# A change to a kernel

A Trainium2 kernel in Tile. Each change is traced through the code before it is run; then its result is given, and at the end why.

## The inputs

From the reference program:

~~~python
kernel_name = 'mk_metaformer_d2_conv_nchw256_5c52e0'
~~~

The reference program's inputs, by name, type and shape:

~~~text
x: float32 [4, 256, 32, 32]
L0_conv_qkv_w: float32 [512, 256]
L0_conv_qkv_b: float32 [512]
L0_conv_proj_w: float32 [256, 256]
L0_conv_proj_b: float32 [256]
L0_conv_pe_w: float32 [256, 1, 3, 3]
L0_conv_pe_b: float32 [256]
L0_conv_g1_w: float32 [128, 256]
L0_conv_g1_b: float32 [128]
L0_conv_g2_w: float32 [1, 128]
L0_conv_g2_b: float32 [1]
L0_ffn_router_w: float32 [8, 256]
L0_ffn_w1: float32 [8, 256, 256]
L0_ffn_b1: float32 [8, 256]
L0_ffn_w2: float32 [8, 256, 256]
L0_ffn_b2: float32 [8, 256]
L1_conv_A_log: float32 [256, 16]
L1_conv_D: float32 [256]
L1_conv_W_delta: float32 [256, 256]
L1_conv_b_delta: float32 [256]
L1_conv_W_B: float32 [256, 16]
L1_conv_W_C: float32 [256, 16]
L1_ffn_Wr: float32 [256, 8]
L1_ffn_br: float32 [8]
L1_ffn_ln_g: float32 [8, 256]
L1_ffn_ln_b: float32 [8, 256]
L1_ffn_W1: float32 [8, 256, 1024]
L1_ffn_b1: float32 [8, 1024]
L1_ffn_W2: float32 [8, 1024, 256]
L1_ffn_b2: float32 [8, 256]
~~~

## The kernel

This version passes the check below. Parts that the changes do not touch are left out, as marked.

~~~python
import math
from contextlib import ExitStack
import concourse.bass as bass
import concourse.tile as tile
from concourse import mybir
from concourse.bass import ts
from concourse.masks import make_identity
from concourse._compat import with_exitstack
F32 = mybir.dt.float32
F16 = mybir.dt.float16
BF16 = mybir.dt.bfloat16
I32 = mybir.dt.int32
AF = mybir.ActivationFunctionType
ALU = mybir.AluOpType
AX = mybir.AxisListType
PSUM = bass.MemoryType.PSUM
P = 128
B = 4
C = 256
CT = C // P
HW = 32
L = HW * HW
NT = L // P
NTA = B * NT
HALF = 512
NHALF = L // HALF
NH = 8
KD = 16
HD = 32
E = 8
HID = 1024
# ... lines 32 to 37 stand in the diff
WIN = 7
WIDE = 256.0
BIG = 2.0 ** 14
@with_exitstack
def metaformer(ctx: ExitStack, tc: tile.TileContext, t: dict, out: bass.AP):
    nc = tc.nc
    cons = ctx.enter_context(tc.tile_pool(name="cons", bufs=1))
    ident = cons.tile([P, P], F32, tag="ident", name="ident")
    make_identity(nc, ident)
    mean_w = cons.tile([P, P], F32, tag="mean_w", name="mean_w")
    nc.vector.memset(mean_w, 1.0 / C)
    ones_row = cons.tile([1, P], F32, tag="ones_row", name="ones_row")
    nc.vector.memset(ones_row, 1.0)
    first = cons.tile([P, E], F32, tag="first", name="first")
    nc.gpsimd.iota(first, [[-1, E]], base=E, channel_multiplier=0,
                   allow_small_or_imprecise_dtypes=True)
    x = [cons.tile([P, CT, L], F32, tag=f"x{b}", name=f"x{b}") for b in range(B)]
    def image(b):
        return t["x"][b].rearrange("(c p) n -> p c n", p=P)
    def load(pool, name, shape, src=None, eng=None):
        w = pool.tile(shape, F32, tag=name, name=name)
        (eng or nc.scalar).dma_start(w, t[name] if src is None else src)
        return w
    def load_rows(pool, name, cols):
        return load(pool, name, [P, CT, cols], t[name].rearrange("(c p) o -> p c o", p=P))
    def layer_norm(dst, src, eps, pool, psum, tag):
        sq = pool.tile([P, CT, L], F32, tag="ln_sq", name="ln_sq")
        for h in range(NHALF):
            cols = ts(h, HALF)
            mean = psum.tile([P, HALF], F32, tag=tag, name="ln_mean")
            for c in range(CT):
                nc.tensor.matmul(mean, mean_w, src[:, c, cols], start=(c == 0), stop=(c == CT - 1))
            for c in range(CT):
                nc.vector.tensor_tensor(dst[:, c, cols], src[:, c, cols], mean, ALU.subtract)
                nc.scalar.activation(sq[:, c, cols], dst[:, c, cols], AF.Square)
        var = psum.tile([P, NT], F32, tag=tag, name="ln_var")
        for n in range(NT):
            for c in range(CT):
                nc.tensor.matmul(var[:, n : n + 1], sq[:, c, ts(n, P)], mean_w[:, 0:1],
                                 start=(c == 0), stop=(c == CT - 1))
        ve = pool.tile([P, NT], F32, tag="ln_ve", name="ln_ve")
        nc.vector.tensor_scalar(ve, var, eps, None, ALU.add)
        sd = pool.tile([P, NT], F32, tag="ln_sd", name="ln_sd")
        nc.scalar.activation(sd, ve, AF.Sqrt)
        r0 = pool.tile([P, NT], F32, tag="ln_r0", name="ln_r0")
        nc.vector.reciprocal(r0, sd)
        rr = pool.tile([P, NT], F32, tag="ln_rr", name="ln_rr")
        nc.vector.tensor_tensor(rr, r0, r0, ALU.mult)
        nc.vector.tensor_tensor(rr, rr, ve, ALU.mult)
        nc.vector.tensor_scalar(rr, rr, -0.5, 1.5, ALU.mult, ALU.add)
        rs = pool.tile([P, NT], F32, tag="ln_rs", name="ln_rs")
        nc.vector.tensor_tensor(rs, r0, rr, ALU.mult)
        for h in range(NHALF):
            rb = psum.tile([P, HALF], F32, tag=tag, name="ln_rb")
            for i in range(HALF // P):
                n = h * (HALF // P) + i
                nc.tensor.matmul(rb[:, ts(i, P)], rs[:, n : n + 1].to_broadcast([P, P]), ident,
# ... lines 95 to 101 stand in the diff
            return pool.tile([P, NTA], F32, tag=name, name=name)
        def wide(a):
            return a.unsqueeze(2).to_broadcast([P, NTA, E])
        prob, red = t3("tk_prob"), t2("tk_red")
        nc.vector.tensor_reduce(red, lg, AX.X, ALU.max)
        nc.vector.tensor_tensor(prob, lg, wide(red), ALU.subtract)
        nc.scalar.activation(prob, prob, AF.Exp)
# ... lines 109 to 115 stand in the diff
            nc.vector.tensor_tensor(score, src, wide(value), ALU.is_equal)
            nc.vector.tensor_tensor(score, score, order, ALU.mult)
            nc.vector.tensor_reduce(red, score, AX.X, ALU.max)
            nc.vector.tensor_tensor(onehot, score, wide(red), ALU.is_equal)
        m1, m2, hot1, hot2 = t2("tk_m1"), t2("tk_m2"), t3("tk_hot1"), t3("tk_hot2")
        best(prob, m1, hot1)
        nc.vector.scalar_tensor_tensor(rest, hot1, -2.0, prob, ALU.mult, ALU.add)
        best(rest, m2, hot2)
        tot = t2("tk_tot")
# ... lines 125 to 130 stand in the diff
        return comb
    def start_acc(acc, comb, b2, pool, psum, tag):
        for g in range(NTA // 4):
            ct_ps = psum.tile([E, 4, P], F32, tag=tag, name="ct_ps")
            for i in range(4):
                nc.tensor.transpose(ct_ps[:, i, :], comb[:, g * 4 + i, :], ident)
            ct = pool.tile([E, 4, P], F32, tag="ct", name="ct")
            nc.scalar.copy(ct, ct_ps)
            for i in range(4):
                y0 = psum.tile([P, C], F32, tag=tag, name="y0")
                nc.tensor.matmul(y0, ct[:, i, :], b2, start=True, stop=True)
                nc.scalar.copy(acc[:, g * 4 + i, :], y0)
    kf = cons.tile([P, 1], F32, tag="kf", name="kf")
    okc = cons.tile([P, 2 * B * NP, R], F32, tag="okc", name="okc")
    with ExitStack() as st:
        wp = st.enter_context(tc.tile_pool(name="a_w", bufs=1))
        wqk = load_rows(wp, "wqk", 4 * P)
        wv = load_rows(wp, "wv", C)
        wproj = load_rows(wp, "wproj", C)
        g1 = load_rows(wp, "g1", P)
        bqk = load(wp, "bqk", [P, 4])
        bv_row = load(wp, "bv_row", [1, C])
        bv_col = load(wp, "bv_col", [P, CT])
        bproj = load(wp, "bproj", [P, CT])
        pe_w = load(wp, "pe_w", [P, CT, 9])
        pe_b = load(wp, "pe_b", [P, CT])
        g1b = load(wp, "g1b", [P, 1])
        g2 = load(wp, "g2", [P, 1])
        g2b = load(wp, "g2b", [P, 1])
        diag = wp.tile([P, CT, 9, P], F32, tag="diag", name="diag")
        for c in range(CT):
            for k in range(9):
                nc.gpsimd.tensor_scalar(diag[:, c, k, :], ident, pe_w[:, c, k : k + 1], None, ALU.mult)
        nc.vector.tensor_scalar(bqk[:, 0:2], bqk[:, 0:2], QS, None, ALU.mult)
        drop = wp.tile([P, P], BF16, tag="drop", name="drop")
        nc.vector.tensor_scalar(drop, ident, -BIG * QS, None, ALU.mult)
# ... lines 167 to 174 left out
        ones = wp.tile([P, HD], F32, tag="ones", name="ones")
        nc.vector.memset(ones, 1.0)
# ... lines 177 to 180 left out
        nc.gpsimd.iota(idx, [[1, WIN + 1]], base=0, channel_multiplier=0,
                       allow_small_or_imprecise_dtypes=True)
        xn = x
        gsum = wp.tile([P, B * NHALF], F32, tag="gsum", name="gsum")
        with tc.tile_pool(name="a_ln", bufs=2) as lp, \
                tc.tile_pool(name="a_lnp", bufs=4, space=PSUM) as psl:
            for b in range(B):
                x_in = lp.tile([P, CT, L], F32, tag="x_in", name="x_in")
                nc.sync.dma_start(x_in, image(b))
                layer_norm(xn[b], x_in, 1e-6, lp, psl, "m")
                for h in range(NHALF):
                    gp = psl.tile([P, HALF], F32, tag="m", name="gp")
# ... lines 193 to 195 left out
                    gr = lp.tile([P, HALF], F32, tag="gr", name="gr")
                    nc.scalar.activation(gr, gp, AF.Relu, bias=g1b)
                    gq = psl.tile([P, HALF], F32, tag="m", name="gq")
                    nc.tensor.matmul(gq, g2.to_broadcast([P, P]), gr, start=True, stop=True)
                    gs = lp.tile([P, HALF], F32, tag="gs", name="gs")
                    i = b * NHALF + h
                    nc.scalar.activation(gs, gq, AF.Sigmoid, bias=g2b, accum_out=gsum[:, i : i + 1])
        def col(name, dt=F32):
            return wp.tile([P, 1], dt, tag=name, name=name)
        nc.vector.tensor_reduce(kf, gsum, AX.X, ALU.add)
        nc.vector.tensor_scalar(kf, kf, 1.0 / B, None, ALU.mult)
        ki, keep, over = col("ki", I32), col("keep"), col("over")
        nc.vector.tensor_copy(ki, kf)
        nc.vector.tensor_copy(keep, ki)
# ... lines 210 to 243 left out
        ends = wp.tile([P, 2, NP, R], F32, tag="ends", name="ends")
# ... lines 245 to 248 left out
        ps1 = st.enter_context(tc.tile_pool(name="a_ps1", bufs=1, space=PSUM))
        wk = st.enter_context(tc.tile_pool(name="a_work", bufs=1))
        p2 = st.enter_context(tc.tile_pool(name="a_p2", bufs=2))
# ... lines 252 to 256 left out
        class Image:
            def __init__(self, b):
# ... lines 259 to 261 left out
                for c in range(CT):
# ... lines 263 to 267 left out
                    nc.scalar.activation(self.vpad[:, c, 1 : HW + 1, 1 : HW + 1],
                                         vp.rearrange("p (r w) -> p r w", w=HW), AF.Identity,
                                         bias=bv_col[:, c : c + 1])
# ... lines 271 to 304 left out
        class Group:
            def __init__(self, b, g):
# ... lines 307 to 319 left out
                tp = wide_ps("ktp")
# ... lines 321 to 344 left out
                sd = p2.tile([P, NP, R], F32, tag="sd", name="sd")
# ... lines 346 to 350 left out
            def begin(self):
                mo, sd = self.mo, self.sd
                self.small = p2.tile([P, NP, R], F32, tag="small", name="small")
                nc.vector.tensor_scalar(self.small, mo[:, 1], 100.0 * QS * QS, None, ALU.is_le)
                br = p2.tile([P, NP, 2, 2, R], F32, tag="br", name="br")
# ... lines 356 to 363 left out
        class Batch:
# ... lines 365 to 371 left out
            def count(self, i, r):
                thr, u = self.cur[:, 0, r : r + 1], self.cur[:, 1, r : r + 1]
                if on_dve(i, r):
                    junk = p2.tile([P, L], BF16, tag="junk_v", name="junk_v", bufs=1)
                    nc.vector.tensor_scalar(junk, self.row(r), thr, None, ALU.is_lt, ALU.add, accum_out=u)
                else:
                    junk = p2.tile([P, L], BF16, tag="junk_a", name="junk_a", bufs=1)
# ... lines 379 to 398 left out
                pick = p2.tile([P, 2, R], I32, tag="pick", name="pick")
# ... lines 400 to 536 left out
    def attention_by_bits(st):
        wp = st.enter_context(tc.tile_pool(name="a_w", bufs=1))
        ps_s = st.enter_context(tc.tile_pool(name="a_ps_s", bufs=2, space=PSUM))
        ps1 = st.enter_context(tc.tile_pool(name="a_ps1", bufs=2, space=PSUM))
# ... lines 541 to 559 left out
        dram = st.enter_context(tc.tile_pool(name="b_dram", bufs=1, space=bass.MemoryType.DRAM))
# ... lines 561 to 564 left out
        p2 = st.enter_context(tc.tile_pool(name="a_p2", bufs=2))
        with tc.For_i(0, B, 1) as b:
# ... lines 567 to 587 left out
            for g in range(2):
# ... lines 589 to 597 left out
                for j in range(4):
# ... lines 599 to 614 left out
                    junk = p2.tile([P, L], F16, tag="junk", name="junk", bufs=1)
                    for n in range(NT):
                        nc.vector.tensor_scalar(junk, s[n], 0.0, None, ALU.is_ge, ALU.add,
                                                accum_out=cnt[:, n : n + 1])
# ... lines 619 to 621 left out
                    for bit in range(30, -1, -1):
                        nc.vector.scalar_tensor_tensor(cand, key, 1 << bit, flip,
                                                       ALU.bitwise_or, ALU.bitwise_xor)
                        for n in range(NT):
                            nc.vector.tensor_scalar(junk, s[n], candf[:, n : n + 1], None, ALU.is_ge, ALU.add,
                                                    accum_out=cnt[:, n : n + 1])
# ... lines 628 to 636 left out
                    for n in range(NT):
                        one = slice(n, n + 1)
# ... lines 639 to 642 left out
                        nc.vector.tensor_scalar(junk, s[n], kthf[:, one], None, ALU.is_gt, ALU.add,
                                                accum_out=gt[:, one])
# ... lines 645 to 650 left out
                        nc.vector.scalar_tensor_tensor(pr, pr, 1.0, rank, ALU.mult, ALU.mult,
                                                       accum_out=den[:, one])
                        pT = p2.tile([P, NT, P], F32, tag="pT", name="pT")
                        for h in range(NHALF):
                            tp = ps1.tile([P, 4, P], F32, tag="tp", name="tp")
# ... lines 656 to 666 left out
            for c in range(CT):
                for h in range(NHALF):
# ... lines 669 to 674 left out
                    for i in range(4):
                        nc.tensor.matmul(ap_[:, ts(i, P)], oT[:, h * 4 + i, ts(c, P)], ident,
                                         start=False, stop=(i == 3))
                    nc.scalar.activation(a[:, c, ts(h, HALF)], ap_, AF.Identity, bias=pe_b[:, c : c + 1])
            for c in range(CT):
                for h in range(NHALF):
# ... lines 681 to 684 left out
                    xs = xb[:, c, ts(h, HALF)]
                    nc.vector.scalar_tensor_tensor(xs, pp, bproj[:, c : c + 1], xs, ALU.add, ALU.add)
            nc.sync.dma_start(x_out[bass.ds(b, 1)].rearrange("o (c p) n -> p (o c) n", p=P), xb)
        for i in range(B):
            nc.sync.dma_start(x[i], x_out[i].rearrange("(c p) n -> p c n", p=P))
    bad = cons.tile([1, 1], I32, tag="bad", name="bad")
    with tc.tile_pool(name="g_ps", bufs=1, space=PSUM) as pool_p, tc.tile_pool(name="g_sb", bufs=1) as pool_s:
        fine = pool_s.tile([P, 1], F32, tag="fine", name="fine")
        nc.vector.tensor_reduce(fine, okc, AX.XY, ALU.min)
        tot = pool_p.tile([P, 1], F32, tag="tot", name="tot")
        nc.tensor.matmul(tot, mean_w, fine, start=True, stop=True)
        nc.vector.tensor_scalar(bad, tot[0:1], (P - 0.5) / C, None, ALU.is_lt)
    again = nc.values_load(bad[0:1, 0:1], min_val=0, max_val=1,
                           skip_runtime_bounds_check_because="a comparison gives 0 or 1")
    with tc.If(again > 0), ExitStack() as st:
        attention_by_bits(st)
    with ExitStack() as st:
        wp = st.enter_context(tc.tile_pool(name="m0_w", bufs=1))
        p2 = st.enter_context(tc.tile_pool(name="m0_p2", bufs=2))
        psl = st.enter_context(tc.tile_pool(name="m0_psl", bufs=1, space=PSUM))
        ps2 = st.enter_context(tc.tile_pool(name="m0_ps2", bufs=2, space=PSUM))
        ps3 = st.enter_context(tc.tile_pool(name="m0_ps3", bufs=3, space=PSUM))
        rw = load_rows(wp, "rw0", E)
        b1 = load(wp, "b1_0", [P, E, CT])
        b2 = load(wp, "b2_0", [E, C])
        w1 = wp.tile([P, E, CT, C], F32, tag="w1", name="w1")
        w2 = wp.tile([P, E, CT, C], F32, tag="w2", name="w2")
        for e in range(E):
            nc.sync.dma_start(w1[:, e], t["w1_0"][e].rearrange("(c p) f -> p c f", p=P))
            nc.sync.dma_start(w2[:, e], t["w2_0"][e].rearrange("(c p) f -> p c f", p=P))
        tn = [wp.tile([P, CT, L], F32, tag=f"tn{b}", name=f"tn{b}") for b in range(B)]
        lg = psl.tile([P, NTA, E], F32, tag="lg", name="lg")
        for b in range(B):
            layer_norm(tn[b], x[b], 1e-5, p2, ps2, "m")
            nc.gpsimd.tensor_tensor(x[b], x[b], tn[b], ALU.add)
            for n in range(NT):
                for c in range(CT):
                    nc.tensor.matmul(lg[:, b * NT + n, :], tn[b][:, c, ts(n, P)], rw[:, c, :],
                                     start=(c == 0), stop=(c == CT - 1))
        comb = top2(lg, wp)
        acc = wp.tile([P, NTA, C], F32, tag="acc", name="acc")
        start_acc(acc, comb, b2, p2, ps2, "m")
        for e in range(E):
            for b in range(B):
                for h in range(NHALF):
                    hid = p2.tile([P, CT, HALF], F32, tag="hid", name="hid", bufs=3)
                    for f in range(CT):
                        hp = ps3.tile([P, HALF], F32, tag="hp", name="hp")
                        for c in range(CT):
                            nc.tensor.matmul(hp, w1[:, e, c, ts(f, P)], tn[b][:, c, ts(h, HALF)],
                                             start=(c == 0), stop=(c == CT - 1))
                        nc.scalar.activation(hid[:, f, :], hp, AF.Gelu, bias=b1[:, e, f : f + 1])
                    for i in range(4):
                        n = b * NT + h * 4 + i
                        y = ps2.tile([P, C], F32, tag="y", name="y")
                        for f in range(CT):
                            nc.tensor.matmul(y, hid[:, f, ts(i, P)], w2[:, e, f, :],
                                             start=(f == 0), stop=(f == CT - 1))
                        nc.vector.scalar_tensor_tensor(acc[:, n, :], y, comb[:, n, e : e + 1], acc[:, n, :],
                                                       ALU.mult, ALU.add)
        for b in range(B):
            for c in range(CT):
                for h in range(NHALF):
                    tp = ps2.tile([P, 4, P], F32, tag="m", name="tp")
                    for i in range(4):
# ... lines 750 to 755 stand in the diff
        p2 = st.enter_context(tc.tile_pool(name="s_p2", bufs=2))
        dram = st.enter_context(tc.tile_pool(name="s_dram", bufs=2, space=bass.MemoryType.DRAM))
        ps_m = st.enter_context(tc.tile_pool(name="s_ps_m", bufs=2, space=PSUM))
        ps_h = st.enter_context(tc.tile_pool(name="s_ps_h", bufs=2, space=PSUM))
        ps_y = st.enter_context(tc.tile_pool(name="s_ps_y", bufs=1, space=PSUM))
        wd = load_rows(wp, "wd", C)
        wbc = load_rows(wp, "wbc", 2 * NS)
        bd = load(wp, "bd", [P, CT])
        dsk = load(wp, "dskip", [P, CT])
        am = load(wp, "a_log", [P, CT, NS])
        nc.scalar.activation(am, am, AF.Exp)
        nc.vector.tensor_scalar(am, am, -1.0, None, ALU.mult)
        def rows_flipped(a):
            return a.rearrange("p (r w) -> p r w", w=HW)[:, ::-1, :]
        def cols_flipped(a):
            return a.rearrange("p (r w) -> p w r", w=HW)[:, ::-1, :]
        def grid(a):
            return a.rearrange("p (r w) -> p r w", w=HW)
        class Prep:
            def __init__(self, b):
                self.b = b
                self.delta = p2.tile([P, CT, L], F32, tag="delta", name="delta")
                self.dx = p2.tile([P, CT, L], F32, tag="dx", name="dx")
                self.bc = dram.tile([2 * NS, L], F32, tag="bc_d", name="bc_d")
            def steps(self):
# ... lines 781 to 783 left out
                for h in range(NHALF):
                    cols = ts(h, HALF)
                    mean = ps_m.tile([P, HALF], F32, tag="m", name="ln_mean")
                    for c in range(CT):
                        nc.tensor.matmul(mean, mean_w, x[b][:, c, cols], start=(c == 0), stop=(c == CT - 1))
                    yield
                    for c in range(CT):
                        nc.vector.tensor_tensor(xm[:, c, cols], x[b][:, c, cols], mean, ALU.subtract)
                        nc.scalar.activation(sq[:, c, cols], xm[:, c, cols], AF.Square)
                yield
                var = ps_m.tile([P, NT], F32, tag="m", name="ln_var")
                for n in range(NT):
                    for c in range(CT):
                        nc.tensor.matmul(var[:, n : n + 1], sq[:, c, ts(n, P)], mean_w[:, 0:1],
                                         start=(c == 0), stop=(c == CT - 1))
                yield
                ve, sd, r0, rr, rs = (p1.tile([P, NT], F32, tag=f"ln_{i}", name=f"ln_{i}")
                                      for i in ("ve", "sd", "r0", "rr", "rs"))
                nc.vector.tensor_scalar(ve, var, 1e-6, None, ALU.add)
                nc.scalar.activation(sd, ve, AF.Sqrt)
                yield
                nc.vector.reciprocal(r0, sd)
                nc.vector.tensor_tensor(rr, r0, r0, ALU.mult)
                nc.vector.tensor_tensor(rr, rr, ve, ALU.mult)
                nc.vector.tensor_scalar(rr, rr, -0.5, 1.5, ALU.mult, ALU.add)
                nc.vector.tensor_tensor(rs, r0, rr, ALU.mult)
                for h in range(NHALF):
                    rb = ps_m.tile([P, HALF], F32, tag="m", name="ln_rb")
                    for i in range(HALF // P):
                        n = h * (HALF // P) + i
                        nc.tensor.matmul(rb[:, ts(i, P)], rs[:, n : n + 1].to_broadcast([P, P]), ident,
# ... lines 815 to 820 left out
                for h in range(NHALF):
# ... lines 822 to 825 left out
                    nc.scalar.copy(bc[:, ts(h, HALF)], bp)
                nc.sync.dma_start(self.bc, bc)
                yield
                for c in range(CT):
                    for h in range(NHALF):
                        cols = ts(h, HALF)
# ... lines 832 to 851 left out
                        nc.vector.scalar_tensor_tensor(x[b][:, c, cols], xm[:, c, cols], dsk[:, c : c + 1],
                                                       x[b][:, c, cols], ALU.mult, ALU.add)
                    yield
        class Scan:
# ... lines 856 to 862 left out
            def inputs(self):
# ... lines 864 to 873 left out
                nc.scalar.copy(grid(self.u_r), rows_flipped(self.u))
                nc.scalar.copy(grid(self.u_c), cols_flipped(self.u))
            def direction(self, i):
# ... lines 877 to 888 left out
                if i == 0:
                    self.hp = ps_h.tile([P, L], F32, tag="hp", name="hp")
                for h in range(NHALF):
                    nc.tensor.matmul(self.hp[:, ts(h, HALF)], ident, view[:, ts(h, HW // NHALF), :],
                                     start=(i == 0), stop=(i == 3))
            def output(self, y):
                yc = p2.tile([P, L], F32, tag="yc", name="yc")
                nc.vector.tensor_tensor(yc, self.hp, self.cb, ALU.mult)
                for h in range(NHALF):
                    nc.tensor.matmul(y[:, ts(h, HALF)], ident, yc[:, ts(h, HALF)],
                                     start=(self.s == 0), stop=(self.s == NS - 1))
                if self.s == NS - 1:
                    xs = x[self.b][:, self.c]
                    nc.vector.scalar_tensor_tensor(xs, y, 0.25, xs, ALU.mult, ALU.add)
        preps = [Prep(0)]
        for _ in preps[0].steps():
            pass
        order = [(b, c, s) for b in range(B) for c in range(CT) for s in range(NS)]
        scans, steps, y, ys = [], iter(()), None, []
        AHEAD = 2
        for i in range(len(order) + AHEAD):
            if i < len(order):
                b, c, s = order[i]
                scans.append(Scan(preps[b], c, s))
                scans[i].rows()
            k = i - 1
            if 0 <= k < len(order):
                scans[k].inputs()
            k = i - 2
            if k < 0:
                continue
            b, c, s = order[k]
            if c == 0 and s == 0 and b + 1 < B:
                preps.append(Prep(b + 1))
                steps = preps[-1].steps()
            ys.append(ps_y.tile([P, L], F32, tag="y", name="y") if s == 0 else ys[-1])
            scans[k].direction(0)
            if k > 0:
                scans[k - 1].output(ys[k - 1])
            for d in (1, 2, 3):
                scans[k].direction(d)
            next(steps, None)
# ... lines 931 to 996 stand in the diff
    f = np.float32
    a = {}
    def cols(v):
        v = v.reshape(*v.shape[:-1], -1, P)
        return np.moveaxis(v, -1, 0)
    a["x"] = i["x"].reshape(B, C, L)
    w = i["L0_conv_qkv_w"].reshape(NH, 2 * KD + HD, C)
    bias = i["L0_conv_qkv_b"].reshape(NH, 2 * KD + HD)
    wqk = np.zeros((C, 2, NH, 32), f)
    bqk = np.zeros((2, NH, 32), f)
    for k in range(2):
        wqk[:, k, :, :KD] = w[:, k * KD : (k + 1) * KD].transpose(2, 0, 1)
        bqk[k, :, :KD] = bias[:, k * KD : (k + 1) * KD]
    a["wqk"] = wqk.reshape(C, 4 * P)
    a["bqk"] = cols(bqk.reshape(4 * P))
    a["wv"] = w[:, 2 * KD :].reshape(C, C).T
    a["bv_row"] = bias[:, 2 * KD :].reshape(1, C)
    a["bv_col"] = cols(bias[:, 2 * KD :].reshape(C))
    a["wproj"] = i["L0_conv_proj_w"].T
    a["bproj"] = cols(i["L0_conv_proj_b"])
    a["pe_w"] = i["L0_conv_pe_w"].reshape(CT, P, 9).transpose(1, 0, 2)
    a["pe_b"] = cols(i["L0_conv_pe_b"])
    a["g1"] = i["L0_conv_g1_w"].T
    a["g1b"] = i["L0_conv_g1_b"].reshape(P, 1)
    a["g2"] = i["L0_conv_g2_w"].reshape(P, 1)
    a["g2b"] = np.repeat(i["L0_conv_g2_b"].reshape(1, 1), P, axis=0)
    a["rw0"] = i["L0_ffn_router_w"].T
    a["w1_0"] = i["L0_ffn_w1"]
    a["b1_0"] = cols(i["L0_ffn_b1"])
# ... lines 1026 to 1028 left out
    a["dskip"] = cols(i["L1_conv_D"])
    a["wd"] = i["L1_conv_W_delta"]
    a["bd"] = cols(i["L1_conv_b_delta"])
    a["wbc"] = np.concatenate([i["L1_conv_W_B"], i["L1_conv_W_C"]], axis=1)
    a["wr1"] = i["L1_ffn_Wr"]
    a["br1"] = i["L1_ffn_br"].reshape(1, E)
    a["ln_g1"] = cols(i["L1_ffn_ln_g"])
    a["ln_b1"] = cols(i["L1_ffn_ln_b"])
    a["w1_1"] = i["L1_ffn_W1"]
    a["b1_1"] = cols(i["L1_ffn_b1"])
    a["w2_1"] = i["L1_ffn_W2"]
    a["b2_1"] = i["L1_ffn_b2"]
    return {k: np.ascontiguousarray(v) for k, v in a.items()}
def kernel(**inputs):
# ... lines 1043 to 1046 left out
    for name, v in _layout(inputs).items():
        arrays[f"in_{name}"] = v
        args[name] = nc.dram_tensor(f"in_{name}", v.shape, mybir.dt.from_np(v.dtype), kind="ExternalInput").ap()
    out = nc.dram_tensor("out_0", (B, C, L), F32, kind="ExternalOutput").ap()
# ... lines 1051 to 1053 left out
    return r.results[0]["out_0"].reshape(B, C, HW, HW)
~~~

## The check

Each version is built for the chip and then run in the instruction-level simulator with its race detector on. The run must end, and the outputs must be finite and agree with the reference within bounds. A version can fail by a data race, a semaphore race, a deadlock, NaN or inf, wrong values, a read of memory that it has not written, or a refusal by the build. The simulator fills memory that was never written with NaN and refuses most reads of bytes that still belong to an earlier tile. Tile gives a tile its slot at its first write; tiles of one tag take their slots in the order in which the code first writes them, while other ready work may be reordered; a deadlock over slots is found when the kernel is built. The race detector takes semaphore waits and drains, with what follows from them, as order. Queue order serves between TensorE's matmuls and transposes, except in the row-tile case below; on another engine it does not order a compute instruction's write after an earlier compute instruction's read, whatever the distance. It also counts as data races, when nothing orders them, two engines on one PSUM bank and 32-partition quadrant, reads included; two matmuls from different row tiles of one tiling mode into one bank and quadrant; and two Pool instructions in which different Q7 cores both read or both write the same 16 partitions, the cores being counted from each operand's start partition. A wait on an engine's compute instruction covers its earlier compute instructions. Most reads of SBUF or PSUM bytes last written under another tensor's name are refused, padding included.

## Change 1, to the kernel above

~~~diff
--- before.py
+++ after.py
@@ -32,6 +32,8 @@
 NF = HID // P
 NS = 16
 SCALE = KD ** -0.5
+T = 256
+NTILE = 2 * B * L // T + E - 1
 NP = NT // 2
 R = 8
 QS = 2.0 ** -10
@@ -95,7 +97,7 @@
                                  start=True, stop=True)
             for c in range(CT):
                 nc.vector.tensor_tensor(dst[:, c, ts(h, HALF)], dst[:, c, ts(h, HALF)], rb, ALU.mult)
-    def top2(lg, pool):
+    def top2(lg, pool, hots=None, wts=None, keep=None):
         def t3(name):
             return pool.tile([P, NTA, E], F32, tag=name, name=name)
         def t2(name):
@@ -109,7 +111,8 @@
         nc.vector.tensor_reduce(red, prob, AX.X, ALU.add)
         nc.vector.reciprocal(red, red)
         nc.vector.tensor_tensor(prob, prob, wide(red), ALU.mult)
-        score, rest, comb = t3("tk_score"), t3("tk_rest"), t3("tk_comb")
+        score, rest = t3("tk_score"), t3("tk_rest")
+        comb = (keep or pool).tile([P, NTA, E], F32, tag="tk_comb", name="tk_comb")
         order = first.unsqueeze(1).to_broadcast([P, NTA, E])
         def best(src, value, onehot):
             nc.vector.tensor_reduce(value, src, AX.X, ALU.max)
@@ -125,6 +128,10 @@
         nc.vector.tensor_tensor(tot, m1, m2, ALU.add)
         nc.vector.tensor_scalar(tot, tot, 1e-12, None, ALU.max)
         nc.vector.reciprocal(tot, tot)
+        if hots is not None:
+            hots += [hot1, hot2]
+            for k, m in enumerate((m1, m2)):
+                nc.vector.tensor_tensor(wts[:, k], m, tot, ALU.mult)
         nc.vector.tensor_tensor(comb, hot1, hot2, ALU.add)
         nc.vector.tensor_tensor(comb, comb, prob, ALU.mult)
         nc.vector.tensor_tensor(comb, comb, wide(tot), ALU.mult)
@@ -750,6 +757,13 @@
                         nc.tensor.transpose(tp[:, i, :], acc[:, b * NT + h * 4 + i, ts(c, P)], ident)
                     xs = x[b][:, c, ts(h, HALF)]
                     nc.vector.tensor_tensor(xs, tp.rearrange("p a b -> p (a b)"), xs, ALU.add)
+    dram = ctx.enter_context(tc.tile_pool(name="slots", bufs=1, space=bass.MemoryType.DRAM))
+    slots_x = dram.tile([NTILE * T, C], F32, tag="slots_x", name="slots_x")
+    slots_y = dram.tile([NTILE * T, C], F32, tag="slots_y", name="slots_y")
+    zeros = cons.tile([P, C], F32, tag="zeros", name="zeros")
+    nc.vector.memset(zeros, 0.0)
+    nc.sync.dma_start(slots_x.rearrange("(a p) c -> p a c", p=P),
+                      zeros.unsqueeze(1).to_broadcast([P, NTILE * T // P, C]))
     with ExitStack() as st:
         wp = st.enter_context(tc.tile_pool(name="s_w", bufs=1))
         p1 = st.enter_context(tc.tile_pool(name="s_p1", bufs=1))
@@ -931,66 +945,207 @@
         scans[-1].output(ys[-1])
     with ExitStack() as st:
         wp = st.enter_context(tc.tile_pool(name="m1_w", bufs=1))
-        p2 = st.enter_context(tc.tile_pool(name="m1_p2", bufs=2))
-        psl = st.enter_context(tc.tile_pool(name="m1_psl", bufs=1, space=PSUM))
-        ps2 = st.enter_context(tc.tile_pool(name="m1_ps2", bufs=2, space=PSUM))
-        ps3 = st.enter_context(tc.tile_pool(name="m1_ps3", bufs=3, space=PSUM))
         rw = load_rows(wp, "wr1", E)
         br = load(wp, "br1", [1, E])
-        lng = load(wp, "ln_g1", [P, E, CT])
-        lnb = load(wp, "ln_b1", [P, E, CT])
-        b1 = load(wp, "b1_1", [P, E, NF])
         b2 = load(wp, "b2_1", [E, C])
-        tn = [wp.tile([P, CT, L], F32, tag=f"tn{b}", name=f"tn{b}") for b in range(B)]
-        lg = psl.tile([P, NTA, E], F32, tag="lg", name="lg")
-        with tc.tile_pool(name="m1_ln", bufs=1) as lp:
+        w2 = wp.tile([P, E, NF, C], F32, tag="w2", name="w2")
+        for e in range(E):
+            nc.sync.dma_start(w2[:, e], t["w2_1"][e].rearrange("(f p) d -> p f d", p=P))
+        def small(name, shape, dt=F32):
+            return wp.tile([P, *shape], dt, tag=name, name=name)
+        lg = small("lg", [NTA, E])
+        slot = small("slot", [2, NTA], I32)
+        wts = small("wts", [2, NTA])
+        which = wp.tile([1, NTILE], I32, tag="which", name="which")
+        with ExitStack() as sa:
+            pa = sa.enter_context(tc.tile_pool(name="m1_a", bufs=1))
+            psa = sa.enter_context(tc.tile_pool(name="m1_psa", bufs=3, space=PSUM))
+            psl = sa.enter_context(tc.tile_pool(name="m1_psl", bufs=1, space=PSUM))
+            def tmp(name, shape, dt=F32):
+                return pa.tile([P, *shape], dt, tag=name, name=name)
+            before = tmp("before", [P])
+            nc.gpsimd.memset(before, 1.0)
+            nc.gpsimd.affine_select(out=before, in_=before, pattern=[[1, P]], compare_op=ALU.is_gt,
+                                    fill=0.0, base=0, channel_multiplier=-1)
+            ones = tmp("ones", [P])
+            nc.vector.memset(ones, 1.0)
+            br_ps = psl.tile([P, E], F32, tag="lg", name="br_ps")
+            nc.tensor.matmul(br_ps, ones_row, br, start=True, stop=True)
+            brs = tmp("brs", [E])
+            nc.vector.tensor_copy(brs, br_ps)
+            tok = tmp("tok", [NTA, C])
+            var = tmp("var", [NTA])
+            lg_ps = psl.tile([P, NTA, E], F32, tag="lg", name="lg_ps")
             for b in range(B):
-                xt = lp.tile([P, CT, L], F32, tag="xt", name="xt", bufs=2)
-                layer_norm(xt, x[b], 1e-5, lp, ps2, "m")
-                for n in range(NT):
+                d = pa.tile([P, CT, L], F32, tag="d", name="d", bufs=2)
+                for h in range(NHALF):
+                    cols = ts(h, HALF)
+                    mean = psa.tile([P, HALF], F32, tag="m", name="mean")
                     for c in range(CT):
-                        nc.tensor.matmul(lg[:, b * NT + n, :], xt[:, c, ts(n, P)], rw[:, c, :],
-                                         start=(c == 0), stop=False)
-                    nc.tensor.matmul(lg[:, b * NT + n, :], ones_row, br, start=False, stop=True)
-                layer_norm(tn[b], xt, 1e-5, lp, ps2, "m")
-        comb = top2(lg, wp)
-        acc = wp.tile([P, NTA, C], F32, tag="acc", name="acc")
-        start_acc(acc, comb, b2, p2, ps2, "m")
-        for e in range(E):
-            w1 = p2.tile([P, CT, HID], F32, tag="w1", name="w1")
-            nc.sync.dma_start(w1, t["w1_1"][e].rearrange("(c p) f -> p c f", p=P))
-            w2 = p2.tile([P, NF, C], F32, tag="w2", name="w2")
-            nc.sync.dma_start(w2, t["w2_1"][e].rearrange("(f p) d -> p f d", p=P))
+                        nc.tensor.matmul(mean, mean_w, x[b][:, c, cols], start=(c == 0), stop=(c == CT - 1))
+                    for c in range(CT):
+                        nc.vector.tensor_tensor(d[:, c, cols], x[b][:, c, cols], mean, ALU.subtract)
+                for a in range(NT // 2):
+                    tp = psa.tile([P, 2, C], F32, tag="t", name="tp")
+                    for i in range(2):
+                        for c in range(CT):
+                            nc.tensor.transpose(tp[:, i, ts(c, P)], d[:, c, ts(a * 2 + i, P)], ident)
+                    n = b * NT + a * 2
+                    nc.vector.tensor_copy(tok[:, n : n + 2], tp)
+                    for i in range(2):
+                        junk = pa.tile([P, C], BF16, tag="junk", name="junk", bufs=2)
+                        nc.scalar.activation(junk, tp[:, i], AF.Square, accum_out=var[:, n + i : n + i + 1])
+                    for i in range(2):
+                        for c in range(CT):
+                            nc.tensor.matmul(lg_ps[:, n + i, :], d[:, c, ts(a * 2 + i, P)], rw[:, c, :],
+                                             start=(c == 0), stop=(c == CT - 1))
+            def rsqrt(dst, v):
+                sd, r0 = tmp("rs_sd", [NTA]), tmp("rs_r0", [NTA])
+                nc.scalar.activation(sd, v, AF.Sqrt)
+                nc.vector.reciprocal(r0, sd)
+                nc.vector.tensor_tensor(sd, r0, r0, ALU.mult)
+                nc.vector.tensor_tensor(sd, sd, v, ALU.mult)
+                nc.vector.tensor_scalar(sd, sd, -0.5, 1.5, ALU.mult, ALU.add)
+                nc.vector.tensor_tensor(dst, r0, sd, ALU.mult)
+            ve, s1, s2 = tmp("ve", [NTA]), tmp("s1", [NTA]), tmp("s2", [NTA])
+            nc.vector.tensor_scalar(var, var, 1.0 / C, None, ALU.mult)
+            nc.vector.tensor_scalar(ve, var, 1e-5, None, ALU.add)
+            rsqrt(s1, ve)
+            nc.vector.tensor_tensor(ve, s1, s1, ALU.mult)
+            nc.vector.tensor_tensor(ve, ve, var, ALU.mult)
+            nc.vector.tensor_scalar(ve, ve, 1e-5, None, ALU.add)
+            rsqrt(s2, ve)
+            nc.vector.tensor_tensor(s2, s2, s1, ALU.mult)
+            nc.vector.tensor_tensor(lg, lg_ps, s1.unsqueeze(2).to_broadcast([P, NTA, E]), ALU.mult)
+            nc.vector.tensor_tensor(lg, lg, brs.unsqueeze(1).to_broadcast([P, NTA, E]), ALU.add)
+            for n in range(NTA):
+                nc.vector.tensor_scalar(tok[:, n], tok[:, n], s2[:, n : n + 1], None, ALU.mult)
+            comb = top2(lg, pa, hots := [], wts, wp)
+            both = tmp("both", [NTA, E])
+            nc.vector.tensor_tensor(both, hots[0], hots[1], ALU.add)
+            flat = both.rearrange("p n e -> p (n e)")
+            pre = psa.tile([P, NTA, E], F32, tag="m", name="pre")
+            nc.tensor.matmul(pre.rearrange("p n e -> p (n e)"), before, flat, start=True, stop=True)
+            tot = psa.tile([P, NTA, E], F32, tag="m", name="tot")
+            nc.tensor.matmul(tot.rearrange("p n e -> p (n e)"), ones, flat, start=True, stop=True)
+            tote = tmp("tote", [E, NTA])
+            nc.vector.tensor_copy(tote, tot.rearrange("p n e -> p e n"))
+            keep = tmp("keep", [E, NTA])
+            nc.vector.memset(keep, 1.0)
+            nc.vector.memset(keep[:, :, 0:1], 0.0)
+            cum = tmp("cum", [E, NTA])
+            nc.vector.tensor_tensor_scan(cum.rearrange("p e n -> p (e n)"), keep.rearrange("p e n -> p (e n)"),
+                                         tote.rearrange("p e n -> p (e n)"), 0.0, ALU.mult, ALU.add)
+            steps = tmp("steps", [NTA * P // T])
+            nc.gpsimd.iota(steps, [[T, NTA * P // T]], base=0, channel_multiplier=0,
+                           allow_small_or_imprecise_dtypes=True)
+            more = tmp("more", [E, NTA * P // T])
+            nc.vector.tensor_tensor(more, cum[:, :, NTA - 1 : NTA].to_broadcast([P, E, NTA * P // T]),
+                                    steps.unsqueeze(1).to_broadcast([P, E, NTA * P // T]), ALU.is_gt)
+            tiles, ends, firsts, one = tmp("tiles", [E]), tmp("ends", [E]), tmp("firsts", [E]), tmp("one", [E])
+            nc.vector.tensor_reduce(tiles, more, AX.X, ALU.add)
+            nc.vector.memset(one, 1.0)
+            nc.vector.tensor_tensor_scan(ends, one, tiles, 0.0, ALU.mult, ALU.add)
+            nc.vector.tensor_tensor(firsts, ends, tiles, ALU.subtract)
+            nc.vector.tensor_scalar(firsts, firsts, float(T), None, ALU.mult)
+            place = tmp("place", [E, NTA])
+            nc.vector.tensor_tensor(place, cum, tote, ALU.subtract)
+            nc.vector.tensor_tensor(place, place, firsts.unsqueeze(2).to_broadcast([P, E, NTA]), ALU.add)
+            nc.vector.tensor_tensor(place, place, pre.rearrange("p n e -> p e n"), ALU.add)
+            pick = tmp("pick", [NTA, E])
+            slotf = tmp("slotf", [NTA])
+            for k in range(2):
+                nc.vector.tensor_tensor(pick, hots[k], place.rearrange("p e n -> p n e"), ALU.mult)
+                nc.vector.tensor_reduce(slotf, pick, AX.X, ALU.add)
+                nc.vector.tensor_copy(slot[:, k], slotf)
+            ids = tmp("ids", [NTILE])
+            nc.gpsimd.iota(ids, [[1, NTILE]], base=0, channel_multiplier=0, allow_small_or_imprecise_dtypes=True)
+            past = tmp("past", [NTILE, E])
+            nc.vector.tensor_tensor(past, ids.unsqueeze(2).to_broadcast([P, NTILE, E]),
+                                    ends.unsqueeze(1).to_broadcast([P, NTILE, E]), ALU.is_ge)
+            expert = tmp("expert", [NTILE])
+            nc.vector.tensor_reduce(expert, past, AX.X, ALU.add)
+            nc.vector.tensor_scalar(expert, expert, float(E - 1), None, ALU.min)
+            nc.vector.tensor_copy(which, expert[0:1])
+            for n in range(NTA):
+                for k in range(2):
+                    nc.gpsimd.indirect_dma_start(
+                        out=slots_x, out_offset=bass.IndirectOffsetOnAxis(ap=slot[:, k, n : n + 1], axis=0),
+                        in_=tok[:, n], in_offset=None)
+        with ExitStack() as sb:
+            pb = sb.enter_context(tc.tile_pool(name="m1_b", bufs=2))
+            ps_t = sb.enter_context(tc.tile_pool(name="m1_ps_t", bufs=2, space=PSUM))
+            ps_h = sb.enter_context(tc.tile_pool(name="m1_ps_h", bufs=3, space=PSUM))
+            ps_y = sb.enter_context(tc.tile_pool(name="m1_ps_y", bufs=2, space=PSUM))
+            for i in range(NTILE):
+                e = nc.values_load(which[0:1, i : i + 1], engines=[mybir.EngineType.SP, mybir.EngineType.DVE],
+                                   min_val=0, max_val=E - 1,
+                                   skip_runtime_bounds_check_because="the minimum with E - 1 of a count")
+                w1 = pb.tile([P, CT, HID], F32, tag="w1", name="w1")
+                nc.sync.dma_start(w1, t["w1_1"][bass.ds(e, 1)].rearrange("o (c p) f -> p (o c) f", p=P))
+                lng = pb.tile([P, CT], F32, tag="lng", name="lng")
+                nc.sync.dma_start(lng, t["ln_g1"][:, bass.ds(e, 1)].rearrange("p o c -> p (o c)"))
+                lnb = pb.tile([P, CT], F32, tag="lnb", name="lnb")
+                nc.sync.dma_start(lnb, t["ln_b1"][:, bass.ds(e, 1)].rearrange("p o c -> p (o c)"))
+                b1 = pb.tile([P, NF], F32, tag="b1", name="b1")
+                nc.sync.dma_start(b1, t["b1_1"][:, bass.ds(e, 1)].rearrange("p o f -> p (o f)"))
+                xs = pb.tile([P, T // P, C], F32, tag="xs", name="xs")
+                nc.sync.dma_start(xs, slots_x[ts(i, T)].rearrange("(a p) c -> p a c", p=P))
+                w2e = pb.tile([P, NF, C], F32, tag="w2e", name="w2e")
+                nc.vector.tensor_copy(w2e, w2[:, bass.ds(e, 1)].rearrange("p o f d -> p (o f) d"))
+                tp = ps_t.tile([P, CT, T], F32, tag="tp", name="tp")
+                for a in range(T // P):
+                    for c in range(CT):
+                        nc.tensor.transpose(tp[:, c, ts(a, P)], xs[:, a, ts(c, P)], ident)
+                xe = pb.tile([P, CT, T], F32, tag="xe", name="xe")
+                for c in range(CT):
+                    nc.vector.tensor_scalar(xe[:, c], tp[:, c], lng[:, c : c + 1], lnb[:, c : c + 1],
+                                            ALU.mult, ALU.add)
+                hid = pb.tile([P, NF, T], F32, tag="hid", name="hid")
+                for f in range(NF):
+                    if f % 2 == 0:
+                        hp = ps_h.tile([P, 2, T], F32, tag="hp", name="hp")
+                    for c in range(CT):
+                        nc.tensor.matmul(hp[:, f % 2], w1[:, c, ts(f, P)], xe[:, c],
+                                         start=(c == 0), stop=(c == CT - 1))
+                    nc.scalar.activation(hid[:, f], hp[:, f % 2], AF.Gelu, bias=b1[:, f : f + 1])
+                yp = ps_y.tile([P, T // P, C], F32, tag="yp", name="yp")
+                for a in range(T // P):
+                    for f in range(NF):
+                        nc.tensor.matmul(yp[:, a], hid[:, f, ts(a, P)], w2e[:, f, :],
+                                         start=(f == 0), stop=(f == NF - 1))
+                ys = pb.tile([P, T // P, C], F32, tag="ys", name="ys")
+                nc.vector.tensor_copy(ys, yp)
+                nc.sync.dma_start(slots_y[ts(i, T)].rearrange("(a p) c -> p a c", p=P), ys)
+        with ExitStack() as sc:
+            pc = sc.enter_context(tc.tile_pool(name="m1_c", bufs=4))
+            ps_o = sc.enter_context(tc.tile_pool(name="m1_ps_o", bufs=2, space=PSUM))
+            ps_c = sc.enter_context(tc.tile_pool(name="m1_ps_c", bufs=2, space=PSUM))
             for b in range(B):
-                xe = p2.tile([P, CT, L], F32, tag="xe", name="xe", bufs=1)
-                for c in range(CT):
-                    nc.gpsimd.tensor_scalar(xe[:, c], tn[b][:, c], lng[:, e, c : c + 1], lnb[:, e, c : c + 1],
-                                            ALU.mult, ALU.add)
-                for h in range(NHALF):
-                    hid = p2.tile([P, NF, HALF], F32, tag="hid", name="hid")
-                    for f in range(NF):
-                        hp = ps3.tile([P, HALF], F32, tag="hp", name="hp")
-                        for c in range(CT):
-                            nc.tensor.matmul(hp, w1[:, c, ts(f, P)], xe[:, c, ts(h, HALF)],
-                                             start=(c == 0), stop=(c == CT - 1))
-                        nc.scalar.activation(hid[:, f, :], hp, AF.Gelu, bias=b1[:, e, f : f + 1])
+                for h in range(NHALF):
+                    op = [ps_o.tile([P, 4, P], F32, tag=f"op{c}", name="op") for c in range(CT)]
                     for i in range(4):
                         n = b * NT + h * 4 + i
-                        y = ps2.tile([P, C], F32, tag="y", name="y")
-                        for f in range(NF):
-                            nc.tensor.matmul(y, hid[:, f, ts(i, P)], w2[:, f, :],
-                                             start=(f == 0), stop=(f == NF - 1))
-                        nc.vector.scalar_tensor_tensor(acc[:, n, :], y, comb[:, n, e : e + 1], acc[:, n, :],
-                                                       ALU.mult, ALU.add)
-        for b in range(B):
-            for c in range(CT):
-                for h in range(NHALF):
-                    tp = ps2.tile([P, 4, P], F32, tag="m", name="tp")
-                    for i in range(4):
-                        nc.tensor.transpose(tp[:, i, :], acc[:, b * NT + h * 4 + i, ts(c, P)], ident)
-                    xs = x[b][:, c, ts(h, HALF)]
-                    nc.vector.tensor_tensor(xs, tp.rearrange("p a b -> p (a b)"), xs, ALU.add)
-            nc.sync.dma_start(out[b].rearrange("(c p) n -> p c n", p=P), x[b])
+                        ct_ps = ps_c.tile([E, P], F32, tag="ct_ps", name="ct_ps")
+                        nc.tensor.transpose(ct_ps, comb[:, n, :], ident)
+                        ct = pc.tile([E, P], F32, tag="ct", name="ct")
+                        nc.scalar.copy(ct, ct_ps)
+                        for c in range(CT):
+                            nc.tensor.matmul(op[c][:, i], b2[:, ts(c, P)], ct, start=(i == 0), stop=False)
+                        for k in range(2):
+                            yk = pc.tile([P, C], F32, tag=f"y{k}", name="yk", bufs=8)
+                            nc.gpsimd.indirect_dma_start(
+                                out=yk, out_offset=None, in_=slots_y,
+                                in_offset=bass.IndirectOffsetOnAxis(ap=slot[:, k, n : n + 1], axis=0))
+                            dg = pc.tile([P, P], F32, tag=f"dg{k}", name="dg")
+                            nc.vector.tensor_scalar(dg, ident, wts[:, k, n : n + 1], None, ALU.mult)
+                            for c in range(CT):
+                                nc.tensor.matmul(op[c][:, i], yk[:, ts(c, P)], dg, start=False,
+                                                 stop=(k == 1 and i == 3))
+                    for c in range(CT):
+                        xs = x[b][:, c, ts(h, HALF)]
+                        nc.vector.tensor_tensor(xs, op[c].rearrange("p a b -> p (a b)"), xs, ALU.add)
+                nc.sync.dma_start(out[b].rearrange("(c p) n -> p c n", p=P), x[b])
 def _layout(i):
     import numpy as np
     i = {k: np.asarray(v) for k, v in i.items()}
~~~

### Trace

1. Hunks, in order.
   - Constants `T = 256` and `NTILE = 2*4*1024//256 + 7 = 39`.
   - `top2` gains `hots`, `wts`, `keep`. `comb` may come from another pool, and `wts[:, k]` gets the normalised weights.
   - New DRAM tiles `slots_x` and `slots_y` [9984, 256], `zeros` [P, 256] in `cons`, and one zero-fill DMA.
   - The last FFN becomes three stages: routing and scatter (`m1_a`, PSUM tags `m`, `t`, `lg`), 39 expert tiles (`m1_b`, tags `tp`, `hp`, `yp`), gather and combine (`m1_c`, tags `op0`, `op1`, `ct_ps`). The dense `tn`, `acc` and two `layer_norm` calls go.

2. Shared helper. The first FFN calls `top2(lg, wp)`: `hots` is None and `(keep or pool)` gives `wp`, so it is unchanged. The new call `top2(lg, pa, hots := [], wts, wp)` is legal Python; `comb` lives in `m1_w` and survives `m1_a`. The weights are written after `nc.vector.reciprocal(tot, tot)`, so `m1/tot` and `m2/tot` match the factor in `comb`.

3. PSUM banks. Routing: `m` 3 + `t` 3 + `lg` 1 = 7. Experts: 2 + 3 + 2 = 7. Combine: `op0` 2 + `op1` 2 + `ct_ps` 2 = 6. Each of `tp` [2,256], `hp` [2,256], `yp` [2,256] and `op` [4,128] is 2048 bytes, exactly one bank. Eight exist.

4. SBUF. `cons` visibly holds about 36 KiB (x is 32). `m1_w` is about 68 KiB (`w2` 8*8*256*4 = 64 KiB). `m1_a`: `tok` 32, `d` 16, small tiles about 15, so near 63. The sum is about 167 KiB, below the roughly 208 usable. `m1_b`: 2*(8+8+8+2+2+2) plus small = about 60. `zeros` adds 1 KiB to every phase; the totals of the attention and scan phases rest on lines left out.

5. Layer norms. `d = x - mean`, and `var` sums squares via `accum_out` in fp32 (only `junk` is BF16). `s1 = rsqrt(var/C + 1e-5)`. The second norm sees `d*s1`, whose mean is zero and variance `var*s1*s1`, so `s2 = rsqrt(... + 1e-5)*s1`. `rsqrt` reads `r0` in its last line before the second call rewrites the tag. Logits are `lg_ps*s1 + brs`, equal to the old `xt @ rw + br`. `br_ps` is copied to `brs` before `lg_ps` takes the single `lg` slot.

6. Could `start` in `lg_ps` wipe another open group? Each column group is c=0 then c=1, closed before the next begins. A later clear removes bits and not data, as the Trainium skill's "PSUM — Partial Sum Buffer" states, and finished columns receive no more additions. `tp` is read by VectorE (`tensor_copy`) and ScalarE (`Square`) in one bank; Tile orders same-bank accesses of two engines within a tensor. Closed.

7. Slot arithmetic. `before[q,p]` keeps 1 where `p - q > 0`, so `pre` counts earlier partitions strictly. `tot` sums over partitions. `keep` is 0 at n=0, which restarts the scan per expert; `cum - tote` is the exclusive count. Can a count exceed 16 steps? A token picks an expert at most once, so counts reach 4096, and `4096 > 0, 256, ..., 3840` gives 16 tiles. The sum of ceilings over 8192 picks is at most 32 + 7 = 39 = NTILE. `place` is `firsts*256` plus rank; largest row is below 9984. One expert in each onehot gives one integer in `slotf`, exact in fp32 and int32.

8. Expert ids. Tile i counts `ends[e] <= i`. With `ends = [4, 9, ...]`, tile 0 gives 0, tile 4 gives 1, and tiles past the last give 8, clipped to 7. `which` gets row 0 as int32. The bounds `min_val=0, max_val=E-1` hold.

9. Unwritten reads? `slots_x` is zero-filled whole (78 blocks of 128 rows), then 64 scatters name distinct rows. Does anything order them after the fill and before the loads? All name the tile `slots_x`, so Tile inserts completion waits; queue position is not relied on. All 39 trips write `slots_y[ts(i, T)]`, including padding rows, so every gathered row is written under its own name. Zero rows give finite GELU results.

10. Expert trip. Trip 0: `w1` arrives as [P, 2, 1024]; `ln_g1` laid out [P, E, CT] gives [P, 2] after slicing; `b1_1` gives [P, 8]. `w2[:, bass.ds(e, 1)]` moves dim 1 only, so partitions are untouched, and DVE has the value because `engines` names SP and DVE, the two engines that use `e`. Trip 19 reuses freed slots of its tags, with bufs=2; trip 38 is the same with rows 9728..9983. Transposes give channels on partitions, `xe` is affine from PSUM with SBUF pointer scalars, `hp` halves are closed groups, and `yp` returns tokens on partitions. For odd f, PE writes the bank that ScalarE reads for f-1; Tile serialises that pair. Register pressure from 39 loaded values cannot be settled from the printed lines; each value's uses end within its trip.

11. Combine bank. `op[c]` is one bank. At i=0 the `b2` matmul has `start=True` and clears the bank. At i=1, `start=False` lands on columns 128..255 with clear bits and overwrites; the two `yk` matmuls then add. At i=3, k=1, `stop` is true. Could a later i run before the clear? The tile's slot is taken at its first write, the i=0 matmul, and its `ct` is produced first; MATMULs keep program order on PE. The K=8 and K=128 products both start at row 0, so they are not distinct row tiles of one mode. Output is `yk.T @ diag(w)`, [channel, token], matching `x[b][:, c, ts(h, HALF)]`.

12. Operand legality. No VectorE instruction has two PSUM inputs: `place` with `pre`, `lg` with `s1`, `op[c]` with `xs`. Pool touches only SBUF and DRAM; the indirect DMAs are issued from gpsimd with equal dtypes. The zero fill repeats its source only, which is permitted. Pool's `memset` and `affine_select` on `before` share start partition 0 and carry a Tile wait.

13. Slots and removed waits. In `m1_c`, `op` holds 2 slots per tag and each is released by its own add; `yk` has 8, `ct` and `dg` 4, first written in code order. The dense block's waits vanish with its tiles. No cycle appears.

14. Forecast: no fault was met. The riskiest access is the gather from `slots_y` by computed index, closed by the 39-tile bound and by the full store `slots_y[ts(i, T)]`. Remaining doubt lies with runtime values in registers and phase sizes on lines left out. A pass is expected.

Verdict before the run: it passes the check (chance of passing: 77 in 100).

### Result

The version passed the check. It also gave the right result on a Trainium2 chip.

## Why change 1 passed

A near version produced NaN or inf:

~~~text
NonfiniteError: slots_x_28317 has 25088 nan elements, 38.28125%
~~~

From that version to this one:

~~~diff
--- before.py
+++ after.py
@@ -758,4 +758,11 @@
                     xs = x[b][:, c, ts(h, HALF)]
                     nc.vector.tensor_tensor(xs, tp.rearrange("p a b -> p (a b)"), xs, ALU.add)
+    dram = ctx.enter_context(tc.tile_pool(name="slots", bufs=1, space=bass.MemoryType.DRAM))
+    slots_x = dram.tile([NTILE * T, C], F32, tag="slots_x", name="slots_x")
+    slots_y = dram.tile([NTILE * T, C], F32, tag="slots_y", name="slots_y")
+    zeros = cons.tile([P, C], F32, tag="zeros", name="zeros")
+    nc.vector.memset(zeros, 0.0)
+    nc.sync.dma_start(slots_x.rearrange("(a p) c -> p a c", p=P),
+                      zeros.unsqueeze(1).to_broadcast([P, NTILE * T // P, C]))
     with ExitStack() as st:
         wp = st.enter_context(tc.tile_pool(name="s_w", bufs=1))
@@ -939,7 +946,4 @@
     with ExitStack() as st:
         wp = st.enter_context(tc.tile_pool(name="m1_w", bufs=1))
-        dram = st.enter_context(tc.tile_pool(name="m1_dram", bufs=1, space=bass.MemoryType.DRAM))
-        slots_x = dram.tile([NTILE * T, C], F32, tag="slots_x", name="slots_x")
-        slots_y = dram.tile([NTILE * T, C], F32, tag="slots_y", name="slots_y")
         rw = load_rows(wp, "wr1", E)
         br = load(wp, "br1", [1, E])
~~~

Each expert's group of token rows is rounded up to whole tiles of `T = 256` rows, so the scatters cannot fill every row of `slots_x`. They write one row per pick, 2 × 4096 = 8192 of 39 × 256 = 9984. At least 1792 rows receive no token, yet every trip loads a whole tile with `slots_x[ts(i, T)]`.

The line that keeps this right is the fill `nc.sync.dma_start(slots_x.rearrange("(a p) c -> p a c", p=P), zeros...)`, 78 blocks of 128 rows. The near version declared `slots_x` in the last block and had no fill. Its message reports 25088 NaN elements at 38.28125%: 25088 / 0.3828125 = 65536 = 256 × 256, the size of one tile load, and 25088 / 256 = 98 rows. That fits a tile with 158 token rows; likely the load into `xs`, since the message names only the tensor. The rule is the checker's: never-written memory holds NaN.

The fill and the scatters write the same tile, so Tile's dependency tracking orders them; the Trainium skill's "DMA: Bandwidth & Descriptors" says queue placement alone would not. `slots_y` needs no fill, because all 39 trips store a full tile. Leftover padding on a chip was not run: padding rows are never gathered, but whether a NaN there spreads through `nc.tensor.transpose` is not stated.

The trace in hindsight. Step 9 decided it: it asked about unwritten reads, found "zero-filled whole (78 blocks of 128 rows)", and found every `slots_y` row stored; both recount correctly, as does the 39-tile bound in step 7.

Step 14 ranks the `slots_y` gather as the riskiest access; the near run shows the whole-tile load of `slots_x` was the exposed one, which step 9 had already closed.

Step 4 left the attention and scan sizes to unprinted lines, and step 10 left register pressure open. The pass settles both for this build, and the chip run gave the right result.

To carry over. When rows are scattered into a buffer padded to whole tiles and then loaded tile by tile, count the rows the scatters write against the rows the loads read, and find the line that writes the remainder before the first load.
